# A change to a kernel

A Trainium2 kernel in raw Bass. Each change is traced through the code before it is run; then its result is given, and at the end why.

## The inputs

The reference program's inputs, by name, type and shape:

~~~text
x: float32 [8, 256, 256]
cond_256: float32 [8, 64]
L0_cond_Wq: float32 [256, 256]
L0_cond_Wk: float32 [256, 256]
L0_cond_Wv: float32 [256, 256]
L0_cond_Wo: float32 [256, 256]
L0_cond_g1w: float32 [256, 64]
L0_cond_g1b: float32 [256]
L0_cond_b1w: float32 [256, 64]
L0_cond_b1b: float32 [256]
L0_cond_g2w: float32 [256, 64]
L0_cond_g2b: float32 [256]
L0_cond_b2w: float32 [256, 64]
L0_cond_b2b: float32 [256]
L0_cond_gate_w: float32 [1024, 256]
L0_cond_hid_w: float32 [1024, 256]
L0_cond_out_w: float32 [256, 1024]
~~~

## The kernel

This version passes the check below. Parts that the changes do not touch are left out, as marked.

~~~python
from contextlib import ExitStack
import concourse.bass as bass
from concourse import mybir
F32 = mybir.dt.float32
F32R = mybir.dt.float32r
I32 = mybir.dt.int32
ALU = mybir.AluOpType
ACT = mybir.ActivationFunctionType
AX = mybir.AxisListType
P = 128
B, T, D = 8, 256, 256
HEADS, DH = 16, 16
HIDDEN = 1024
DT = 64
KT = D // P
TT = T // P
HT = HIDDEN // P
SLOTS = HEADS // 2
GROUPS = 4
CHUNKS = 8
EPS = 1e-6
QSCALE = 1.0 / 4.0
# ... lines 23 to 29 stand in the diff
NEWTON_STEPS = 3 + 4 * NEWTONS
class Step:
    def __init__(self, i, parity, looped):
        self.i, self.parity, self.looped = i, parity, looped
        inside = (lambda b: True) if looped else (lambda b: 0 <= b < B)
        self.a = i + 2 if inside(i + 2) else None
# ... lines 36 to 39 left out
        self.first = not looped and i == -2
    def at(self, i):
        return not self.looped and self.i == i
def steps(engine, emit):
    for i in range(-2, LOOP_FROM):
        emit(Step(i, i % 2, False))
    with engine.Fori(LOOP_FROM // 2, LOOP_TO // 2) as pair:
        for u in range(2):
            emit(Step(pair * 2 + u, u, True))
    for i in range(LOOP_TO, B + 2):
        emit(Step(i, i % 2, False))
F_START = 1
STORE_START = 16
def layer_kernel(nc, x_t, cond_t, cond_w, cond_b, w_attn, w_gate, w_hid, w_out, consts, score_rows, out_t):
    ctx = ExitStack()
    with ctx:
# ... lines 56 to 61 left out
        x_sb = sb("x_sb", [P, KT, B * T])
# ... lines 63 to 65 left out
        ident, rows_lo, rows_hi = const_sb[:, 0:P], const_sb[:, P:P + 1], const_sb[:, P + 1:P + 2]
# ... lines 67 to 80 left out
        norm_sq = norm_y = norm_x
        h_hi, h_lo = sb("h_hi", [P, 2, KT, T], F32R), sb("h_lo", [P, 2, KT, T], F32R)
        g_hi, g_lo = sb("g_hi", [P, KT, T], F32R), sb("g_lo", [P, KT, T], F32R)
        qk = sb("qk", [P, KT, 4, T], F32R)
        Q_HI, Q_LO, K_HI, K_LO = range(4)
        stack = [sb(f"stack{n}", [P, SLOTS, 2, T], F32R) for n in range(2)]
        v_aug = [sb(f"v_aug{n}", [P, TT, 2, SLOTS, 32]) for n in range(2)]
        m_raw = sb("m_raw", [P, TT, 2, SLOTS])
        m_split = sb("m_split", [P, TT, 2, 2, SLOTS], F32R)
        m_rows = sb("m_rows", [32, T])
        probs = sb("probs", [P, 2, 2, 2, T])
        on_hi, on_lo = sb("on_hi", [P, 2, T], F32R), sb("on_lo", [P, 2, T], F32R)
        s_pack = sb("s_pack", [P, 2, T])
        o_norm = s_pack
# ... lines 95 to 98 left out
        act_f, s_bcast, x1 = place(0, 0, 4), place(0, 4, 2), place(0, 6, 2)
        resid = raw[1][:, 0:4 * T].rearrange("p (b a t) -> p b a t", b=2, t=T)
        y_sb, o_pack = place(1, 4, 2), place(1, 6, 2)
        th, o_part, s_part = place(2, 0, 2), place(2, 2, 2), place(2, 4, 2)
        s_recip = s_part
        s_ps = pb("s_ps", [P, 2, 2, T])
        st_ps = pb("st_ps", [P, 2, 2, T])
        o_ps = pb("o_ps", [P, 2, 2, T])
        dense = [pb(f"dense{n}", [P, 2, T]) for n in range(2)]
        x_loaded = [sem(f"x_loaded{n}") for n in range(3)]
        cond_loaded, const_loaded, score_rows_loaded = sem("cond_loaded"), sem("const_loaded"), sem("score_rows_loaded")
# ... lines 110 to 114 left out
        squares = [sem(f"squares{n}") for n in range(2)]
# ... lines 116 to 122 left out
        norm_hi = [sem(f"norm_hi{n}") for n in range(2)]
        norm_lo = [sem(f"norm_lo{n}") for n in range(2)]
        q_done, k_done, v_done = sem("q_done"), sem("k_done"), sem("v_done")
        qk_hi_ready, qk_lo_ready, v_ready = sem("qk_hi_ready"), sem("qk_lo_ready"), sem("v_ready")
        stack_loaded = [sem(f"stack_loaded{n}") for n in range(GROUPS)]
        scores_done, maxed, m_hi_ready, m_split_ready = sem("scores_done"), sem("maxed"), sem("m_hi_ready"), sem("m_split_ready")
        m_turned, m_rows_ready, m_loaded = sem("m_turned"), sem("m_rows_ready"), sem("m_loaded")
        scores_t_done, exp_done, pv_done = sem("scores_t_done"), sem("exp_done"), sem("pv_done")
        o_parts_ready, o_packed, s_spread, s_inverted, o_normed = (
            sem("o_parts_ready"), sem("o_packed"), sem("s_spread"), sem("s_inverted"), sem("o_normed"))
        on_hi_ready, on_lo_ready = sem("on_hi_ready"), sem("on_lo_ready")
        wo_done, x1_ready, resid_ready = sem("wo_done"), sem("x1_ready"), sem("resid_ready")
        f1_done, tanh_ready, silu_ready, act_ready = sem("f1_done"), sem("tanh_ready"), sem("silu_ready"), sem("act_ready")
        act_hi_ready, act_lo_ready, f2_done, y_ready, y_stored = (
            sem("act_hi_ready"), sem("act_lo_ready"), sem("f2_done"), sem("y_ready"), sem("y_stored"))
# ... lines 138 to 143 left out
        def tokens(b):
            return bass.ds(b * T, T)
        def norm_buffer_free(engine, st, n):
            if n == 0 and (st.looped or st.a >= 2):
                engine.wait_ge(v_done, st.a - 1)
# ... lines 149 to 152 left out
        def _(sp):
            def load_x(n, lo, hi):
                sp.dma_start(x_sb[:, :, lo * T:hi * T], x_t[:, :, lo * T:hi * T]).then_inc(x_loaded[n], 16)
            load_x(0, 0, 1)
            for counts in (act_ready, act_hi_ready, act_lo_ready, y_ready):
                sp.sem_inc(counts, F_START)
            sp.sem_inc(y_stored, STORE_START)
# ... lines 160 to 170 left out
            def stack_group(st, g):
                if st.c is not None:
                    sp.wait_ge(scores_t_done, CHUNKS * st.c + 2 * g + 2)
                if st.first and g == 0:
                    sp.wait_ge(filled, FILLS)
                if g == 0:
                    sp.wait_ge(qk_lo_ready, 2 * (st.a + 1))
                dst = stack[st.parity]
                sp.dma_start(dst[3:P:4, 2 * g:2 * g + 2, 0, :].bitcast(F32), zero_rows[:, :].unsqueeze(1).broadcast_to([32, 2, T])).then_inc(stack_loaded[g], 16)
                for sl in range(2):
                    slot = 2 * g + sl
                    j = slot % 4
                    src = qk[32 * j:32 * j + 32, slot // 4, :, :].bitcast(F32)
                    for r, pair in enumerate((src[:, Q_HI:K_HI + 1:2, :], src[:, Q_LO:K_HI + 1, :], src[:, Q_HI:K_LO + 1:3, :])):
                        sp.dma_start(dst[r:P:4, slot, :, :].bitcast(F32), pair).then_inc(stack_loaded[g], 16)
            def emit(st):
# ... lines 187 to 189 left out
                if st.s is not None:
                    sp.wait_ge(m_rows_ready, st.s + 1)
                    sp.dma_start(stack[1 - st.parity][3:P:4, :, 0, :].bitcast(F32),
                                 m_rows[:, :].unsqueeze(1).broadcast_to([32, SLOTS, T])).then_inc(m_loaded, 16)
# ... lines 194 to 199 left out
                if st.f is not None:
                    sp.wait_ge(y_ready, F_START + st.f + 1)
                    sp.dma_start(out_t[:, :, tokens(st.f)], y_sb).then_inc(y_stored, 16)
            steps(sp, emit)
            sp.wait_ge(y_stored, STORE_START + 16 * B)
        @block.tensor
        def _(pe):
# ... lines 207 to 232 left out
            def stats(st, n, b):
                d = dense_bank(st, STAT1 if n == 0 else STAT2)
                pe.wait_ge(square_sums[n], b + 1)
                product(d[:, 0, :], [(mean_w[:, :], norm_sum[n][:, :])]).then_inc(stats_done[n], 1)
# ... lines 237 to 243 left out
            def values(st):
                d = dense_bank(st, VV)
                h = 1 - st.parity
                for t in range(TT):
                    tok = slice(t * P, t * P + P)
                    last = product(d[:, t, :], three(lambda k: h_hi[:, h, k, tok], lambda k: h_lo[:, h, k, tok],
                                                     lambda k: attn_hi[:, k, 2 * D:3 * D], lambda k: attn_lo[:, k, 2 * D:3 * D],
                                                     range(KT)))
                last.then_inc(v_done, 1)
            def scores(st, chunk):
                g, half = chunk // 2, chunk % 2
                if half == 0:
                    pe.wait_ge(stack_loaded[g], 16 * STACK_DMAS * (st.s + 1))
                pe.wait_ge(maxed, CHUNKS * st.s + chunk)
                buf = stack[1 - st.parity]
                for sl in range(2):
                    for par in range(2):
                        win = slice(64 * par, 64 * par + 64)
                        last = product(s_ps[:, par, sl, :], [(buf[win, 2 * g + sl, 0, half * P:half * P + P],
                                                              buf[win, 2 * g + sl, 1, :])])
                last.then_inc(scores_done, 1)
            def scores_t(st, chunk):
                g, half = chunk // 2, chunk % 2
                if chunk == 0:
                    pe.wait_ge(m_loaded, 16 * (st.c + 1))
                pe.wait_ge(exp_done, CHUNKS * st.c + chunk)
                buf = stack[st.parity]
                for sl in range(2):
                    for par in range(2):
                        win = slice(64 * par, 64 * par + 64)
                        last = product(st_ps[:, par, sl, :], [(buf[win, 2 * g + sl, 1, half * P:half * P + P],
                                                               buf[win, 2 * g + sl, 0, :])])
                last.then_inc(scores_t_done, 1)
            def probs_v(st, chunk):
                g, half = chunk // 2, chunk % 2
                if chunk == 0:
                    pe.wait_ge(v_ready, 2 * (st.c + 1))
                    pe.wait_ge(o_packed, 2 * st.c)
                pe.wait_ge(exp_done, CHUNKS * st.c + chunk + 1)
                for j in range(4):
                    last = nc.tensor.matmul(o_ps[32 * j:32 * j + 32, g // 2, g % 2, :],
                                            v_aug[st.parity][:, half, g % 2, 4 * (g // 2) + j, :],
                                            probs[:, chunk % 2, j % 2, j // 2, :], start=(half == 0), stop=(half == 1))
                last.then_inc(pv_done, 1)
            def max_rows(st):
                d = dense_bank(st, MT)
                pe.wait_ge(m_split_ready, st.s + 1)
                for t in range(TT):
                    lhs = m_split[:, t, :, :, :].rearrange("p a b s -> p (a b s)").bitcast(F32)
                    last = product(d[0:32, 0, t * P:t * P + P], [(lhs, ident)])
                last.then_inc(m_turned, 1)
            def out_proj(st):
                d = dense_bank(st, WO)
                pe.wait_ge(on_hi_ready, st.n + 1)
                pe.wait_ge(on_lo_ready, st.n + 1)
                for m in range(KT):
                    last = product(d[:, m, :], three(columns(attn_hi, 3 * D + m * P), columns(attn_lo, 3 * D + m * P),
                                                     lambda k: on_hi[:, k, :], lambda k: on_lo[:, k, :], range(2)))
                last.then_inc(wo_done, 1)
            def ffn_up(st, m, unit):
                d = dense_bank(st, unit)
                if m == 0:
                    pe.wait_ge(norm_hi[1], st.f + 1)
                    pe.wait_ge(norm_lo[1], st.f + 1)
                for half, (hi, lo) in enumerate(((gate_hi, gate_lo), (hid_hi, hid_lo))):
                    last = product(d[:, half, :], three(columns(hi, m * P), columns(lo, m * P),
                                                        lambda k: g_hi[:, k, :], lambda k: g_lo[:, k, :], range(KT)))
                last.then_inc(f1_done, 1)
            down = {}
            def ffn_down(st, part):
                if part == 0:
                    down["bank"] = dense_bank(st, F2)
                if part < 2:
                    pe.wait_ge(act_hi_ready, F_START + HT * st.f + 4 * (part + 1))
                    pe.wait_ge(act_lo_ready, F_START + HT * st.f + 4 * (part + 1))
# ... lines 319 to 324 left out
                if part == 3:
                    last.then_inc(f2_done, 1)
            pe.wait_ge(cond_loaded, 16 * 3)
            for n in range(4 * KT):
                last = product(s_ps[:, 0, 0, n * B:n * B + B], [(cw_sb[:, n // KT, (n % KT) * P:(n % KT) * P + P], ct_sb[:, :])])
            last.then_inc(gb_product, 1)
            pe.wait_ge(filled, FILLS)
            pe.wait_ge(const_loaded, 16)
            def emit(st):
                A, S, C, N, F = (b is not None for b in (st.a, st.s, st.c, st.n, st.f))
# ... lines 335 to 371 stand in the diff
                        pe.wait_ge(w_lo_done[ATTN], 1)
# ... lines 373 to 434 stand in the diff
            act.dma_start(ct_sb[:, :], cond_t).then_inc(cond_loaded, 16)
            act.dma_start(cw_sb[:, :, :], cond_w).then_inc(cond_loaded, 16)
            act.dma_start(cb_sb[:, :], cond_b).then_inc(cond_loaded, 16)
            act.dma_start(const_sb[:, :], consts).then_inc(const_loaded, 16)
            def split_hi(w):
                act.wait_ge(w_loaded[w], 16)
                nc.scalar.activation(w_hi_sb[w][:, :, :], raw_view(w), ACT.Copy).then_inc(w_hi_done[w], 1)
            def norm_round(st, n, b):
                dst = h_hi[:, st.parity, :, :] if n == 0 else g_hi[:, :, :]
                act.wait_ge(norm_ready[n], 2 * (b + 1))
                norm_buffer_free(act, st, n)
                nc.scalar.activation(dst, norm_y[n][:, :, :], ACT.Copy).then_inc(norm_hi[n], 1)
            def exps(st, chunk):
                act.wait_ge(scores_t_done, CHUNKS * st.c + chunk + 1)
                if chunk >= 2 or st.looped or st.c > 0:
                    act.wait_ge(pv_done, CHUNKS * st.c + chunk - 1)
                nc.scalar.activation(probs[:, chunk % 2, :, :, :], st_ps[:, :, :, :], ACT.Exp).then_inc(exp_done, 1)
            def tanh(st, m):
                act.wait_ge(f1_done, HT * st.f + m + 1)
                act.wait_ge(act_ready, F_START + HT * st.f + max(m - 1, 0))
                bank = dense[UP_UNITS[m] % 2]
                nc.scalar.activation(th[:, m % 2, :], bank[:, 0, :], ACT.Tanh, scale=0.5).then_inc(tanh_ready, 1)
# ... lines 457 to 481 stand in the diff
                    exps(st, 1)
# ... lines 483 to 545 stand in the diff
                    split_hi(HID)
                    split_hi(OUT)
            steps(act, emit)
        @block.vector
        def _(dve):
            def split_lo(w):
                dve.wait_ge(w_hi_done[w], 1)
                nc.vector.tensor_tensor(w_lo_sb[w][:, :, :], raw_view(w), w_hi_sb[w][:, :, :].bitcast(F32),
                                        ALU.subtract).then_inc(w_lo_done[w], 1)
            def stats_turn(st, n, b):
                bank = (STAT1 if n == 0 else STAT2) % 2
                dve.wait_ge(stats_done[n], b + 1)
                dve.wait_ge(newton_step[n], NEWTON_STEPS * b)
                nc.vector.transpose(norm_tr[n][:, :, :].rearrange("p a c -> p (a c)"), dense[bank][:, 0, :]) \
                    .then_inc(stats_turned[n], 1)
                dve.wait_ge(stats_turned[n], b + 1)
                nc.vector.tensor_scalar(newton[n][:, 3, :], norm_tr[n][:, :, 0], EPS, None, ALU.add).then_inc(newton_step[n], 1)
                dve.wait_ge(newton_step[n], NEWTON_STEPS * b + 1)
                nc.vector.tensor_scalar(newton[n][:, 0, :], newton[n][:, 3, :], -0.5, None, ALU.mult).then_inc(newton_step[n], 1)
                nc.vector.tensor_scalar(newton[n][:, 1, :].bitcast(I32), newton[n][:, 3, :].bitcast(I32), -0.5, RSQRT_MAGIC,
                                        ALU.mult, ALU.add).then_inc(newton_step[n], 1)
            def normalise(st, n, b):
# ... lines 568 to 572 left out
                dve.wait_ge(norm_hi[n], b)
                dve.wait_ge(norm_lo[n], b)
                src = x_sb[:, :, tokens(b)] if n == 0 else x1[:, :, :]
                nc.vector.tensor_tensor(norm_x[n][:, :, :], src, norm_inv[:, :].unsqueeze(1).broadcast_to([P, KT, T]),
                                        ALU.mult).then_inc(x_scaled[n], 1)
                dve.wait_ge(x_scaled[n], b + 1)
                for k in range(KT):
                    scale = gb[:, (2 * n) * KT + k, bass.ds(b, 1)]
                    shift = gb[:, (2 * n + 1) * KT + k, bass.ds(b, 1)]
                    nc.vector.tensor_scalar(norm_y[n][:, k, :], norm_x[n][:, k, :], scale, shift, ALU.mult, ALU.add) \
                        .then_inc(norm_ready[n], 1)
            def maxima(st, chunk):
                g, half = chunk // 2, chunk % 2
                dve.wait_ge(scores_done, CHUNKS * st.s + chunk + 1)
                nc.vector.tensor_reduce(m_raw[:, half, :, 2 * g:2 * g + 2], s_ps[:, :, :, :], AX.X, ALU.max).then_inc(maxed, 1)
            def gated(st, m):
                bank = UP_UNITS[m] % 2
                dve.wait_ge(tanh_ready, HT * st.f + m + 1)
                nc.vector.scalar_tensor_tensor(th[:, m % 2, :], th[:, m % 2, :], 1.0, dense[bank][:, 0, :], ALU.add, ALU.mult) \
                    .then_inc(silu_ready, 1)
                dve.wait_ge(silu_ready, HT * st.f + m + 1)
                dve.wait_ge(act_hi_ready, F_START + HT * st.f + max(m - 3, 0))
                dve.wait_ge(act_lo_ready, F_START + HT * st.f + max(m - 3, 0))
                nc.vector.tensor_tensor(act_f[:, m % 4, :], th[:, m % 2, :], dense[bank][:, 1, :], ALU.mult) \
                    .then_inc(act_ready, 1)
# ... lines 598 to 603 stand in the diff
            dve.wait_ge(cond_loaded, 16 * 3)
            nc.vector.tensor_tensor(gb[:, :, :], s_ps[:, 0, 0, 0:4 * KT * B].rearrange("p (a b) -> p a b", b=B),
                                    cb_sb[:, :].unsqueeze(2).broadcast_to([P, 4 * KT, B]), ALU.add).then_inc(gb_ready, 1)
            dve.wait_ge(gb_ready, 1)
            for n in range(3):
                dve.wait_ge(x_loaded[n], 16)
# ... lines 610 to 707 stand in the diff
                    split_lo(HID)
                    split_lo(OUT)
            steps(dve, emit)
        @block.gpsimd
        def _(pool):
            for n in range(2):
                nc.gpsimd.memset(v_aug[n][:, :, :, :, :], 1.0).then_inc(filled, 1)
# ... lines 715 to 718 left out
            def square_x(a):
                pool.wait_ge(norm_hi[0], a)
                pool.wait_ge(norm_lo[0], a)
                nc.gpsimd.tensor_tensor(norm_sq[0][:, :, :], x_sb[:, :, tokens(a)], x_sb[:, :, tokens(a)], ALU.mult) \
                    .then_inc(squares[0], 1)
                add_squares(0, a)
            def add_squares(n, b):
                pool.wait_ge(squares[n], b + 1)
                pool.wait_ge(stats_done[n], b)
                nc.gpsimd.tensor_tensor(norm_sum[n][:, :], norm_sq[n][:, 0, :], norm_sq[n][:, 1, :], ALU.add) \
                    .then_inc(square_sums[n], 1)
            def newtons(n, b):
                v_half, y, w = (newton[n][:, k, :] for k in range(3))
                step = 3
                for _ in range(NEWTONS):
                    for op in (lambda: nc.gpsimd.tensor_tensor(w, y, y, ALU.mult),
                               lambda: nc.gpsimd.tensor_tensor(w, w, v_half, ALU.mult),
                               lambda: nc.gpsimd.tensor_tensor(w, w, three_halves[:, :], ALU.add),
                               lambda: nc.gpsimd.tensor_tensor(y, y, w, ALU.mult)):
                        pool.wait_ge(newton_step[n], NEWTON_STEPS * b + step)
                        op().then_inc(newton_step[n], 1)
                        step += 1
            def norm_rest(st, n, b):
                hi, lo = (h_hi[:, st.parity], h_lo[:, st.parity]) if n == 0 else (g_hi, g_lo)
                pool.wait_ge(norm_hi[n], b + 1)
                norm_buffer_free(pool, st, n)
                nc.gpsimd.tensor_tensor(lo[:, :, :], norm_y[n][:, :, :], hi[:, :, :].bitcast(F32), ALU.subtract) \
                    .then_inc(norm_lo[n], 1)
            def act_rest(st, m):
# ... lines 748 to 753 stand in the diff
                    for w in range(4):
                        pool.wait_ge(w_lo_done[w], 1)
                if A:
                    square_x(st.a)
                    newtons(0, st.a)
# ... lines 759 to 789 stand in the diff
           L0_cond_g2w, L0_cond_g2b, L0_cond_b2w, L0_cond_b2b, L0_cond_gate_w, L0_cond_hid_w, L0_cond_out_w):
    import numpy as np
    import concourse.bacc as bacc
    from concourse.bass_utils import run_bass_kernel_spmd
    def contraction_major(w_t, tiles):
        return np.ascontiguousarray(w_t.reshape(tiles, P, -1).transpose(1, 0, 2))
    w = {k: np.asarray(v) for k, v in dict(q=L0_cond_Wq, k=L0_cond_Wk, v=L0_cond_Wv, o=L0_cond_Wo).items()}
    wv = w["v"].T.reshape(D, 2, 2, 4, DH).transpose(0, 2, 1, 3, 4).reshape(D, D)
    wo = w["o"].T.reshape(2, 2, 4, DH, D).transpose(0, 2, 1, 3, 4).reshape(D, D)
# ... lines 799 to 801 left out
    rows = np.arange(P) % 32 < DH
# ... lines 803 to 825 left out
~~~

## The check

Each version is built for the chip and then run in the instruction-level simulator with its race detector on. The run must end, and the outputs must be finite and agree with the reference within bounds. A version can fail by a data race, a semaphore race, a deadlock, NaN or inf, wrong values, a read of memory that it has not written, or a refusal by the build. The simulator fills memory that was never written with NaN and refuses most reads of bytes that still belong to an earlier tile.

## Change 1, to the kernel above

~~~diff
--- before.py
+++ after.py
@@ -23,7 +23,7 @@
 LOOP_FROM, LOOP_TO = 2, 6
 STACK_DMAS = 7
 RSQRT_MAGIC = float(0x5F3759DF)
-F1A, STAT1, F1B, F1C, F1D, QQ, KK, WO, F1E, F1F, VV, F1G, F1H, STAT2, MT, F2 = range(16)
+F1A, STAT1, F1B, F1C, F1D, VV, F1E, WO, QQ, KK, STAT2, F1F, F1G, F1H, MT, F2 = range(16)
 UP_UNITS = (F1A, F1B, F1C, F1D, F1E, F1F, F1G, F1H)
 FILLS = 5
 NEWTONS = 3
@@ -335,37 +335,50 @@
                 if st.at(1):
                     for w in (GATE, HID, OUT):
                         pe.wait_ge(w_lo_done[w], 1)
-                if C:
-                    scores_t(st, 0)
-                if F:
-                    ffn_up(st, 0, F1A)
-                if A:
-                    stats(st, 0, st.a)
                 if S:
                     if st.at(-1):
                         pe.wait_ge(gb_ready, 1)
                         pe.wait_ge(score_rows_loaded, 32)
                     scores(st, 0)
+                if F:
+                    ffn_up(st, 0, F1A)
+                if C:
+                    scores_t(st, 0)
+                if A:
+                    stats(st, 0, st.a)
+                if F:
+                    ffn_up(st, 1, F1B)
                 if C:
                     probs_v(st, 0)
-                if F:
-                    ffn_up(st, 1, F1B)
                 if S:
                     scores(st, 1)
                 if C:
                     scores_t(st, 1)
                 if F:
                     ffn_up(st, 2, F1C)
+                if C:
+                    probs_v(st, 1)
+                if F:
+                    ffn_up(st, 3, F1D)
                 if S:
                     scores(st, 2)
                 if C:
-                    probs_v(st, 1)
-                if F:
-                    ffn_up(st, 3, F1D)
-                if S:
+                    scores_t(st, 2)
+                if S:
+                    values(st)
                     scores(st, 3)
                 if C:
-                    scores_t(st, 2)
+                    probs_v(st, 2)
+                if F:
+                    ffn_up(st, 4, F1E)
+                if C:
+                    scores_t(st, 3)
+                if N:
+                    out_proj(st)
+                if S:
+                    scores(st, 4)
+                if C:
+                    probs_v(st, 3)
                 if A:
                     if st.first:
                         pe.wait_ge(w_hi_done[ATTN], 1)
@@ -373,62 +386,48 @@
                     pe.wait_ge(norm_hi[0], st.a + 1)
                     pe.wait_ge(norm_lo[0], st.a + 1)
                     project(st, QQ, 0, q_done)
-                if S:
-                    scores(st, 4)
-                if C:
-                    probs_v(st, 2)
+                if C:
+                    scores_t(st, 4)
                 if A:
                     project(st, KK, D, k_done)
                 if S:
                     scores(st, 5)
                 if C:
-                    scores_t(st, 3)
-                if N:
-                    out_proj(st)
+                    probs_v(st, 4)
+                if N:
+                    stats(st, 1, st.n)
+                if F:
+                    ffn_up(st, 5, F1F)
+                if C:
+                    scores_t(st, 5)
+                if F:
+                    ffn_up(st, 6, F1G)
                 if S:
                     scores(st, 6)
                 if C:
-                    probs_v(st, 3)
-                if F:
-                    ffn_up(st, 4, F1E)
+                    probs_v(st, 5)
+                if F:
+                    ffn_up(st, 7, F1H)
+                if C:
+                    scores_t(st, 6)
+                if F:
+                    ffn_down(st, 0)
                 if S:
                     scores(st, 7)
                 if C:
-                    scores_t(st, 4)
-                if F:
-                    ffn_up(st, 5, F1F)
-                if C:
-                    probs_v(st, 4)
-                if S:
-                    values(st)
-                if F:
-                    ffn_up(st, 6, F1G)
-                if C:
-                    scores_t(st, 5)
-                if F:
-                    ffn_up(st, 7, F1H)
-                if N:
-                    stats(st, 1, st.n)
-                if C:
-                    probs_v(st, 5)
+                    probs_v(st, 6)
+                if F:
+                    ffn_down(st, 1)
+                if C:
+                    scores_t(st, 7)
+                if F:
+                    ffn_down(st, 2)
                 if S:
                     max_rows(st)
-                if F:
-                    ffn_down(st, 0)
-                if C:
-                    scores_t(st, 6)
-                if F:
-                    ffn_down(st, 1)
-                if C:
-                    probs_v(st, 6)
-                if F:
-                    ffn_down(st, 2)
-                if C:
-                    scores_t(st, 7)
+                if C:
+                    probs_v(st, 7)
                 if F:
                     ffn_down(st, 3)
-                if C:
-                    probs_v(st, 7)
             steps(pe, emit)
         @block.scalar
         def _(act):
@@ -457,25 +456,52 @@
             def act_round(st, m):
                 act.wait_ge(act_ready, F_START + HT * st.f + m + 1)
                 nc.scalar.activation(act_hi[:, m, :], act_f[:, m % 4, :], ACT.Copy).then_inc(act_hi_ready, 1)
+            def o_parts(st):
+                act.wait_ge(pv_done, CHUNKS * (st.n + 1))
+                act.wait_ge(o_normed, 2 * st.n)
+                nc.scalar.activation(o_part[:, :, :], o_ps[:, :, 0, :], ACT.Identity, scale=rows_lo).then_inc(o_parts_ready, 1)
+                nc.scalar.activation(s_part[:, :, :], o_ps[:, :, 0, :], ACT.Identity, scale=rows_hi).then_inc(o_parts_ready, 1)
+            def q_round(st):
+                for g in range(GROUPS):
+                    act.wait_ge(stack_loaded[g], 16 * STACK_DMAS * st.a)
+                act.wait_ge(q_done, st.a + 1)
+                nc.scalar.activation(qk[:, :, Q_HI, :], dense[QQ % 2][:, :, :], ACT.Copy, scale=QSCALE).then_inc(qk_hi_ready, 1)
+            def k_round(st):
+                act.wait_ge(k_done, st.a + 1)
+                nc.scalar.activation(qk[:, :, K_HI, :], dense[KK % 2][:, :, :], ACT.Copy).then_inc(qk_hi_ready, 1)
+            def o_round(st):
+                act.wait_ge(o_normed, 2 * (st.n + 1))
+                act.wait_ge(wo_done, st.n)
+                nc.scalar.activation(on_hi[:, :, :], o_norm[:, :, :], ACT.Copy).then_inc(on_hi_ready, 1)
+            def square_x1(st):
+                act.wait_ge(x1_ready, st.n + 1)
+                act.wait_ge(norm_hi[1], st.n)
+                act.wait_ge(norm_lo[1], st.n)
+                nc.scalar.activation(norm_sq[1][:, :, :], x1[:, :, :], ACT.Square).then_inc(squares[1], 1)
+            def place_v(st):
+                act.wait_ge(v_done, st.s + 1)
+                if st.looped or st.s >= 2:
+                    act.wait_ge(pv_done, CHUNKS * (st.s - 1))
+                for e in range(2):
+                    src = dense[VV % 2][:, :, P * e:P * e + P].rearrange("p t (s d) -> p t s d", d=DH)
+                    dst = v_aug[1 - st.parity][:, :, e, :, DH * e:DH * e + DH]
+                    nc.scalar.activation(dst, src, ACT.Copy).then_inc(v_ready, 1)
             def emit(st):
                 A, S, C, N, F = (b is not None for b in (st.a, st.s, st.c, st.n, st.f))
                 if st.first:
                     split_hi(ATTN)
-                if st.first:
                     act.wait_ge(const_loaded, 16)
                     act.wait_ge(filled, FILLS)
                 if st.at(1):
                     for w in range(4):
                         act.wait_ge(w_lo_done[w], 1)
                 if N:
-                    act.wait_ge(pv_done, CHUNKS * (st.n + 1))
-                    act.wait_ge(o_normed, 2 * st.n)
-                    nc.scalar.activation(o_part[:, :, :], o_ps[:, :, 0, :], ACT.Identity, scale=rows_lo).then_inc(o_parts_ready, 1)
-                    nc.scalar.activation(s_part[:, :, :], o_ps[:, :, 0, :], ACT.Identity, scale=rows_hi).then_inc(o_parts_ready, 1)
+                    o_parts(st)
+                if F:
+                    tanh(st, 0)
                 if C:
                     exps(st, 0)
                 if F:
-                    tanh(st, 0)
                     tanh(st, 1)
                     act_round(st, 0)
                 if C:
@@ -483,63 +509,49 @@
                 if F:
                     tanh(st, 2)
                     act_round(st, 1)
-                if A:
-                    norm_round(st, 0, st.a)
-                if F:
                     tanh(st, 3)
                     act_round(st, 2)
                 if C:
                     exps(st, 2)
-                if A:
-                    for g in range(GROUPS):
-                        act.wait_ge(stack_loaded[g], 16 * STACK_DMAS * st.a)
-                    act.wait_ge(q_done, st.a + 1)
-                    nc.scalar.activation(qk[:, :, Q_HI, :], dense[QQ % 2][:, :, :], ACT.Copy, scale=QSCALE).then_inc(qk_hi_ready, 1)
-                    act.wait_ge(k_done, st.a + 1)
-                    nc.scalar.activation(qk[:, :, K_HI, :], dense[KK % 2][:, :, :], ACT.Copy).then_inc(qk_hi_ready, 1)
                 if F:
                     act_round(st, 3)
-                if N:
-                    act.wait_ge(o_normed, 2 * (st.n + 1))
-                    act.wait_ge(wo_done, st.n)
-                    nc.scalar.activation(on_hi[:, :, :], o_norm[:, :, :], ACT.Copy).then_inc(on_hi_ready, 1)
+                if S:
+                    place_v(st)
+                if A:
+                    norm_round(st, 0, st.a)
+                if N:
+                    o_round(st)
+                if F:
+                    tanh(st, 4)
                 if C:
                     exps(st, 3)
-                if N:
-                    act.wait_ge(x1_ready, st.n + 1)
-                    act.wait_ge(norm_hi[1], st.n)
-                    act.wait_ge(norm_lo[1], st.n)
-                    nc.scalar.activation(norm_sq[1][:, :, :], x1[:, :, :], ACT.Square).then_inc(squares[1], 1)
-                if F:
-                    tanh(st, 4)
+                if F:
+                    act_round(st, 4)
+                if N:
+                    square_x1(st)
+                if A:
+                    q_round(st)
                 if C:
                     exps(st, 4)
+                if A:
+                    k_round(st)
                 if F:
                     tanh(st, 5)
-                    act_round(st, 4)
-                if S:
-                    act.wait_ge(v_done, st.s + 1)
-                    if st.looped or st.s >= 2:
-                        act.wait_ge(pv_done, CHUNKS * (st.s - 1))
-                    for e in range(2):
-                        src = dense[VV % 2][:, :, P * e:P * e + P].rearrange("p t (s d) -> p t s d", d=DH)
-                        dst = v_aug[1 - st.parity][:, :, e, :, DH * e:DH * e + DH]
-                        nc.scalar.activation(dst, src, ACT.Copy).then_inc(v_ready, 1)
+                if C:
+                    exps(st, 5)
                 if F:
                     tanh(st, 6)
                     act_round(st, 5)
-                if C:
-                    exps(st, 5)
-                if F:
                     tanh(st, 7)
                     act_round(st, 6)
+                if C:
+                    exps(st, 6)
+                if F:
                     act_round(st, 7)
                 if C:
-                    exps(st, 6)
+                    exps(st, 7)
                 if N:
                     norm_round(st, 1, st.n)
-                if C:
-                    exps(st, 7)
                 if st.at(-1):
                     split_hi(GATE)
                 if st.at(0):
@@ -598,6 +610,54 @@
             def invert(st, pair):
                 dve.wait_ge(s_spread, st.n + 1)
                 nc.vector.reciprocal(s_recip[:, pair, :], s_bcast[:, pair, :]).then_inc(s_inverted, 1)
+            def pack(st):
+                dve.wait_ge(o_parts_ready, 2 * (st.n + 1))
+                dve.wait_ge(on_hi_ready, st.n)
+                dve.wait_ge(on_lo_ready, st.n)
+                nc.vector.scalar_tensor_tensor(o_pack[:, :, :], o_ps[:, :, 1, :], rows_hi, o_part[:, :, :],
+                                               ALU.mult, ALU.add).then_inc(o_packed, 1)
+                nc.vector.scalar_tensor_tensor(s_pack[:, :, :], o_ps[:, :, 1, :], rows_lo, s_part[:, :, :],
+                                               ALU.mult, ALU.add).then_inc(o_packed, 1)
+            def swap_sums(st):
+                dve.wait_ge(const_loaded, 16)
+                dve.wait_ge(o_packed, 2 * (st.n + 1))
+                nc.vector.stream_shuffle(s_bcast[:, :, :], s_pack[:, :, :], [(p + DH) % 32 for p in range(32)]) \
+                    .then_inc(s_spread, 1)
+            def divide(st):
+                for pair in range(2):
+                    dve.wait_ge(s_inverted, 2 * st.n + pair + 1)
+                    nc.vector.tensor_tensor(o_norm[:, pair, :], o_pack[:, pair, :], s_recip[:, pair, :], ALU.mult) \
+                        .then_inc(o_normed, 1)
+            def q_rest(st):
+                dve.wait_ge(qk_hi_ready, 2 * st.a + 1)
+                nc.vector.scalar_tensor_tensor(qk[:, :, Q_LO, :], dense[QQ % 2][:, :, :], QSCALE,
+                                               qk[:, :, Q_HI, :].bitcast(F32), ALU.mult, ALU.subtract).then_inc(qk_lo_ready, 1)
+            def k_rest(st):
+                dve.wait_ge(qk_hi_ready, 2 * st.a + 2)
+                nc.vector.tensor_tensor(qk[:, :, K_LO, :], dense[KK % 2][:, :, :], qk[:, :, K_HI, :].bitcast(F32),
+                                        ALU.subtract).then_inc(qk_lo_ready, 1)
+            def add_x(st):
+                dve.wait_ge(wo_done, st.n + 1)
+                dve.wait_ge(squares[1], st.n)
+                dve.wait_ge(resid_ready, st.n)
+                nc.vector.tensor_tensor(x1[:, :, :], dense[WO % 2][:, :, :], x_sb[:, :, tokens(st.n)], ALU.add).then_inc(x1_ready, 1)
+            def split_maxima(st):
+                dve.wait_ge(maxed, CHUNKS * (st.s + 1))
+                dve.wait_ge(m_turned, st.s)
+                nc.vector.tensor_copy(m_split[:, :, :, 0, :], m_raw[:, :, :, :]).then_inc(m_hi_ready, 1)
+                dve.wait_ge(m_hi_ready, st.s + 1)
+                nc.vector.tensor_tensor(m_split[:, :, :, 1, :], m_raw[:, :, :, :], m_split[:, :, :, 0, :].bitcast(F32),
+                                        ALU.subtract).then_inc(m_split_ready, 1)
+            def take_max_rows(st):
+                dve.wait_ge(m_turned, st.s + 1)
+                dve.wait_ge(m_loaded, 16 * st.s)
+                nc.vector.tensor_copy(m_rows[:, :], dense[MT % 2][0:32, 0, :]).then_inc(m_rows_ready, 1)
+            def result(st):
+                dve.wait_ge(f2_done, st.f + 1)
+                dve.wait_ge(resid_ready, st.f + 1)
+                dve.wait_ge(y_stored, STORE_START + 16 * st.f)
+                nc.vector.scalar_tensor_tensor(y_sb, dense[F2 % 2][:, :, :], 0.5, resid[:, st.parity, :, :],
+                                               ALU.mult, ALU.add).then_inc(y_ready, 1)
             nc.vector.memset(mean_w[:, :], 1.0 / D).then_inc(filled, 1)
             nc.vector.memset(zero_rows[:, :], 0.0).then_inc(filled, 1)
             dve.wait_ge(gb_product, 1)
@@ -610,98 +670,67 @@
             dve.wait_ge(const_loaded, 16)
             def emit(st):
                 A, S, C, N, F = (b is not None for b in (st.a, st.s, st.c, st.n, st.f))
+                if S:
+                    maxima(st, 0)
+                if N:
+                    pack(st)
+                if F:
+                    gated(st, 0)
+                if N:
+                    swap_sums(st)
+                if A:
+                    stats_turn(st, 0, st.a)
+                if N:
+                    invert(st, 0)
+                if F:
+                    gated(st, 1)
+                if S:
+                    maxima(st, 1)
+                if F:
+                    gated(st, 2)
+                if N:
+                    invert(st, 1)
+                if F:
+                    gated(st, 3)
+                if S:
+                    maxima(st, 2)
+                if N:
+                    divide(st)
+                if A:
+                    normalise(st, 0, st.a)
+                if S:
+                    maxima(st, 3)
+                if F:
+                    gated(st, 4)
+                if N:
+                    add_x(st)
+                if S:
+                    maxima(st, 4)
+                if A:
+                    q_rest(st)
+                    k_rest(st)
+                if S:
+                    maxima(st, 5)
+                if N:
+                    stats_turn(st, 1, st.n)
+                if F:
+                    gated(st, 5)
+                    gated(st, 6)
+                if S:
+                    maxima(st, 6)
+                if F:
+                    gated(st, 7)
+                if S:
+                    maxima(st, 7)
+                    split_maxima(st)
+                if N:
+                    normalise(st, 1, st.n)
+                if S:
+                    take_max_rows(st)
+                if F:
+                    result(st)
                 if st.first:
                     split_lo(ATTN)
-                if N:
-                    dve.wait_ge(o_parts_ready, 2 * (st.n + 1))
-                    dve.wait_ge(on_hi_ready, st.n)
-                    dve.wait_ge(on_lo_ready, st.n)
-                    nc.vector.scalar_tensor_tensor(o_pack[:, :, :], o_ps[:, :, 1, :], rows_hi, o_part[:, :, :],
-                                                   ALU.mult, ALU.add).then_inc(o_packed, 1)
-                    nc.vector.scalar_tensor_tensor(s_pack[:, :, :], o_ps[:, :, 1, :], rows_lo, s_part[:, :, :],
-                                                   ALU.mult, ALU.add).then_inc(o_packed, 1)
-                    dve.wait_ge(const_loaded, 16)
-                    dve.wait_ge(o_packed, 2 * (st.n + 1))
-                    nc.vector.stream_shuffle(s_bcast[:, :, :], s_pack[:, :, :], [(p + DH) % 32 for p in range(32)]) \
-                        .then_inc(s_spread, 1)
-                if F:
-                    gated(st, 0)
-                if A:
-                    stats_turn(st, 0, st.a)
-                if S:
-                    maxima(st, 0)
-                if N:
-                    invert(st, 0)
-                if F:
-                    gated(st, 1)
-                if S:
-                    maxima(st, 1)
-                if F:
-                    gated(st, 2)
-                if S:
-                    maxima(st, 2)
-                if A:
-                    normalise(st, 0, st.a)
-                if F:
-                    gated(st, 3)
-                if S:
-                    maxima(st, 3)
-                if N:
-                    invert(st, 1)
-                    for pair in range(2):
-                        dve.wait_ge(s_inverted, 2 * st.n + pair + 1)
-                        nc.vector.tensor_tensor(o_norm[:, pair, :], o_pack[:, pair, :], s_recip[:, pair, :], ALU.mult) \
-                            .then_inc(o_normed, 1)
-                if A:
-                    dve.wait_ge(qk_hi_ready, 2 * st.a + 1)
-                    nc.vector.scalar_tensor_tensor(qk[:, :, Q_LO, :], dense[QQ % 2][:, :, :], QSCALE,
-                                                   qk[:, :, Q_HI, :].bitcast(F32), ALU.mult, ALU.subtract) \
-                    .then_inc(qk_lo_ready, 1)
-                if S:
-                    maxima(st, 4)
-                if A:
-                    dve.wait_ge(qk_hi_ready, 2 * st.a + 2)
-                    nc.vector.tensor_tensor(qk[:, :, K_LO, :], dense[KK % 2][:, :, :], qk[:, :, K_HI, :].bitcast(F32),
-                                            ALU.subtract).then_inc(qk_lo_ready, 1)
-                if S:
-                    maxima(st, 5)
-                    maxima(st, 6)
-                if N:
-                    dve.wait_ge(wo_done, st.n + 1)
-                    dve.wait_ge(squares[1], st.n)
-                    dve.wait_ge(resid_ready, st.n)
-                    nc.vector.tensor_tensor(x1[:, :, :], dense[WO % 2][:, :, :], x_sb[:, :, tokens(st.n)], ALU.add) \
-                    .then_inc(x1_ready, 1)
-                if F:
-                    gated(st, 4)
-                if S:
-                    maxima(st, 7)
-                    dve.wait_ge(maxed, CHUNKS * (st.s + 1))
-                    dve.wait_ge(m_turned, st.s)
-                    nc.vector.tensor_copy(m_split[:, :, :, 0, :], m_raw[:, :, :, :]).then_inc(m_hi_ready, 1)
-                    dve.wait_ge(m_hi_ready, st.s + 1)
-                    nc.vector.tensor_tensor(m_split[:, :, :, 1, :], m_raw[:, :, :, :], m_split[:, :, :, 0, :].bitcast(F32),
-                                            ALU.subtract).then_inc(m_split_ready, 1)
-                if F:
-                    gated(st, 5)
-                    gated(st, 6)
-                    gated(st, 7)
-                if N:
-                    stats_turn(st, 1, st.n)
-                if S:
-                    dve.wait_ge(m_turned, st.s + 1)
-                    dve.wait_ge(m_loaded, 16 * st.s)
-                    nc.vector.tensor_copy(m_rows[:, :], dense[MT % 2][0:32, 0, :]) \
-                    .then_inc(m_rows_ready, 1)
-                if N:
-                    normalise(st, 1, st.n)
-                if F:
-                    dve.wait_ge(f2_done, st.f + 1)
-                    dve.wait_ge(resid_ready, st.f + 1)
-                    dve.wait_ge(y_stored, STORE_START + 16 * st.f)
-                    nc.vector.scalar_tensor_tensor(y_sb, dense[F2 % 2][:, :, :], 0.5,
-                                                   resid[:, st.parity, :, :], ALU.mult, ALU.add) \
-                    .then_inc(y_ready, 1)
                 if st.at(-1):
                     split_lo(GATE)
                 if st.at(0):
@@ -748,6 +777,17 @@
                 pool.wait_ge(act_hi_ready, F_START + HT * st.f + m + 1)
                 nc.gpsimd.tensor_tensor(act_lo[:, m, :], act_f[:, m % 4, :], act_hi[:, m, :].bitcast(F32), ALU.subtract) \
                     .then_inc(act_lo_ready, 1)
+            def o_rest(st):
+                pool.wait_ge(on_hi_ready, st.n + 1)
+                pool.wait_ge(wo_done, st.n)
+                nc.gpsimd.tensor_tensor(on_lo[:, :, :], o_norm[:, :, :], on_hi[:, :, :].bitcast(F32), ALU.subtract) \
+                    .then_inc(on_lo_ready, 1)
+            def residual(st):
+                pool.wait_ge(x1_ready, st.n + 1)
+                if st.looped or st.n >= 2:
+                    pool.wait_ge(y_ready, F_START + st.n - 1)
+                nc.gpsimd.tensor_tensor(resid[:, 1 - st.parity, :, :], x1[:, :, :], x_sb[:, :, tokens(st.n)], ALU.add) \
+                    .then_inc(resid_ready, 1)
             def emit(st):
                 A, S, C, N, F = (b is not None for b in (st.a, st.s, st.c, st.n, st.f))
                 if st.at(1):
@@ -759,31 +799,25 @@
                 if F:
                     act_rest(st, 0)
                     act_rest(st, 1)
+                    act_rest(st, 2)
                 if A:
                     norm_rest(st, 0, st.a)
-                if F:
-                    act_rest(st, 2)
-                if N:
-                    pool.wait_ge(on_hi_ready, st.n + 1)
-                    pool.wait_ge(wo_done, st.n)
-                    nc.gpsimd.tensor_tensor(on_lo[:, :, :], o_norm[:, :, :], on_hi[:, :, :].bitcast(F32), ALU.subtract) \
-                        .then_inc(on_lo_ready, 1)
+                if N:
+                    o_rest(st)
                 if F:
                     act_rest(st, 3)
                 if N:
                     add_squares(1, st.n)
-                    pool.wait_ge(x1_ready, st.n + 1)
-                    if st.looped or st.n >= 2:
-                        pool.wait_ge(y_ready, F_START + st.n - 1)
-                    nc.gpsimd.tensor_tensor(resid[:, 1 - st.parity, :, :], x1[:, :, :], x_sb[:, :, tokens(st.n)], ALU.add) \
-                        .then_inc(resid_ready, 1)
                 if F:
                     act_rest(st, 4)
+                if N:
+                    residual(st)
+                    newtons(1, st.n)
+                if F:
                     act_rest(st, 5)
                     act_rest(st, 6)
                     act_rest(st, 7)
                 if N:
-                    newtons(1, st.n)
                     norm_rest(st, 1, st.n)
             steps(pool, emit)
 def kernel(x, cond_256, L0_cond_Wq, L0_cond_Wk, L0_cond_Wv, L0_cond_Wo, L0_cond_g1w, L0_cond_g1b, L0_cond_b1w, L0_cond_b1b,
~~~

### Trace

1. Hunks in order.
 - Unit table: new numbering, so the `dense` bank (unit % 2) changes for several units. VV is 5, F1E 6, WO 7, QQ 8, KK 9, STAT2 10, F1F 11, F1G 12, F1H 13, MT 14, F2 15.
 - PE `emit`, two hunks: new order. `values` moves before `scores(3)`, `out_proj` before QQ, and `max_rows` after `ffn_down(2)`.
 - ACT helpers: `o_parts`, `q_round`, `k_round`, `o_round`, `square_x1`, `place_v` hold the former inline bodies. ACT `emit` is reordered.
 - DVE helpers: `pack`, `swap_sums`, `divide`, `q_rest`, `k_rest`, `add_x`, `split_maxima`, `take_max_rows`, `result`.
 - DVE `emit`: a new block is placed before `if st.first: split_lo(ATTN)`, and the old block after it is removed. `w_lo_done` and `qk_hi_ready` are concerned.
 - Pool: `o_rest` and `residual` are helpers. `act_rest(2)` comes before `norm_rest`, and `newtons(1)` comes earlier.

2. Unit table. PE issues F1A 0, STAT1 1, F1B 2, F1C 3, F1D 4, VV 5, F1E 6, WO 7, QQ 8, KK 9, STAT2 10, F1F 11, F1G 12, F1H 13, F2 15, MT 14. Only MT and F2 are out of numeric order. MT uses bank 0 and F2 bank 1, so each bank still sees ascending units: bank 0 gets ..., 10, 12, 14 and bank 1 gets ..., 11, 13, 15. Readers use the same names: `dense[QQ % 2]`, `dense[KK % 2]`, `dense[WO % 2]`, `UP_UNITS[m] % 2`. The waits in `dense_bank` are left out, so its reuse counts cannot be checked. The printed readers agree with the printed writers.

3. Does `values` at its earlier place read settled operands? At step i it reads `h_hi[:, 1 - parity]`, batch s = i+1. PE passed `norm_hi[0] >= st.a + 1` and the same for `norm_lo[0]` at step i-1, where a was i+1. For s = 0 that is step -2, before `project(QQ)`. The present step's `norm_round` writes the other parity, behind `v_done >= st.a - 1`. `place_v` waits `v_done >= st.s + 1` and, from s = 2, `pv_done >= 8 * (s - 1)`, which covers batch s-2, the last user of that `v_aug` buffer. This closes.

4. The first step of every engine, by hand. `steps` begins at i = -2: a = 0, while s = -1, c = -2, n = -3 and f = -4 are outside 0..7, so only A is true (the printed line gives a; the others follow the batch offsets used by the code). `st.first` is true.
 - Pool: `square_x(0)` waits on `norm_hi[0] >= 0`, passes, then `add_squares(0, 0)`, then `newtons(0, 0)` after DVE's three steps.
 - PE: `stats(st, 0, 0)` waits on `square_sums[0] >= 1`, which is met, and increments `stats_done[0]`.
 - DVE: `stats_turn(st, 0, 0)` raises `newton_step[0]` to 3, and Pool continues to 15. `normalise(st, 0, 0)` raises `norm_ready[0]` to 2.
 - ACT: `split_hi(ATTN)` gives `w_hi_done[ATTN]` = 1, then `norm_round` gives `norm_hi[0]` = 1.
 - Pool: `norm_rest` gives `norm_lo[0]` = 1.
 Up to here every wait is met.

5. Next on PE comes the A block: `if st.first: pe.wait_ge(w_hi_done[ATTN], 1)`, then `pe.wait_ge(w_lo_done[ATTN], 1)`, then the norm waits, then `project(st, QQ, 0, q_done)`. Who raises `w_lo_done[ATTN]`? Only `split_lo`, through `nc.vector.tensor_tensor(w_lo_sb[w]..., ALU.subtract).then_inc(w_lo_done[w], 1)` on DVE. The printed call for ATTN is the one in DVE `emit` under `if st.first`. Its place relative to DVE's A work is the question.

6. DVE at i = -2, in new program order: `stats_turn`, `normalise`, then `if A: q_rest(st); k_rest(st)`, then nothing for S, N or F, and only afterwards `if st.first: split_lo(ATTN)`. `q_rest` starts with `dve.wait_ge(qk_hi_ready, 2 * st.a + 1)`, that is 1. Could something else already have raised `qk_hi_ready` to 1? Its increments are in `q_round` and `k_round` on ACT. `sp.sem_inc` primes only `act_ready`, `act_hi_ready`, `act_lo_ready`, `y_ready` and `y_stored`.

7. ACT at i = -2: `norm_round`, then `q_round`. The `stack_loaded[g] >= 0` waits pass, then comes `act.wait_ge(q_done, st.a + 1)`, that is 1. `q_done` is raised by PE's `project(QQ)`, which stands behind `w_lo_done[ATTN] >= 1`. The cycle is: DVE `q_rest` needs ACT `q_round`; that needs PE `project(QQ)`; that needs DVE `split_lo(ATTN)`, queued after `q_rest`. An engine's stream is consumed in program order and a wait holds what follows it; the Trainium skill (the overview page) gives each engine its own instruction stream, synchronised only through semaphores. Nothing lets `split_lo` pass `q_rest`. In the earlier text `split_lo(ATTN)` stood first in `emit`, ahead of every A wait, so this chain was open there.

8. Remaining places, briefly.
 - ACT: `tanh(0)` before `exps(0)` needs `f1_done`. PE issues `ffn_up(0)` after `scores(0)`, and that waits on `maxed >= 8s`, met by the prior step. This closes.
 - DVE `pack` after `maxima(0)`: PE `scores(0)` waits on nothing of `pack`. This closes.
 - PE `probs_v(0)` needs `o_packed >= 2c`, supplied by `pack` for n = c-1 after `o_parts`, whose `pv_done >= 8 * (n + 1)` is the prior step's. This closes.
 - PE `max_rows` between `ffn_down(2)` and `ffn_down(3)`: DVE `split_maxima` comes before `take_max_rows`, and `result` waits on `f2_done` after both. `normalise(1)` between them depends on Pool's `newtons(1)`, which follows `residual`. This closes.
 - Pool `residual` waits on `y_ready >= F_START + n - 1`, batches up to n-2 = f-1, stored in the prior step. This closes.

9. Can a race come before the stop? In step -2 the work ahead of the blocked waits is the same statistics and normalise chain, each handover with its own wait (`stats_turned`, `newton_step`, `norm_ready`, `norm_hi`). The ATTN split is never reached, so it can conflict with nothing.

10. Weighing. The cycle of steps 5 to 7 lies in the first step, rests only on printed lines and holds on every schedule. No other examined place gives a fault ahead of it. The forecast is that the version will stop with PE on `w_lo_done[ATTN]`, ACT on `q_done` and DVE on `qk_hi_ready`.

Verdict before the run: it deadlocks (chance of passing: 2 in 100).

### Result

The version deadlocked.

~~~text
DeadlockException: Deadlock detected!
simulate(): machine quiescent with 26 timeline(s) still parked — deadlock:
  core 0 I-2621: parked on SemWait { wait: SyncWait { sync_type: semaphore, id: 142, ant_name: Some("q_done"), wait_mode: sem_ge_imm, wait_value: Some(1), wait_reg: None }, receive_overhead_ns: 8 }
  core 0 I-3322: parked on SemWait { wait: SyncWait { sync_type: semaphore, id: 145, ant_name: Some("qk_hi_ready"), wait_mode: sem_ge_imm, wait_value: Some(1), wait_reg: None }, receive_overhead_ns: 7 }
  core 0 I-357: parked on SemWait { wait: SyncWait { sync_type: semaphore, id: 115, ant_name: Some("w_lo_done0"), wait_mode: sem_ge_imm, wait_value: Some(1), wait_reg: None }, receive_overhead_ns: 12 }
[cut]
~~~

## Trying a fix

Steps 5 to 7 already found this cycle: `q_done` >= 1 is ACT's wait in `q_round`, `qk_hi_ready` >= 1 is DVE's in `q_rest`, and `w_lo_done0` >= 1 is PE's for ATTN. The message is cut after these three. `split_lo(ATTN)` has to precede DVE's `q_rest`.

~~~diff
--- before.py
+++ after.py
@@ -671,4 +671,6 @@
             def emit(st):
                 A, S, C, N, F = (b is not None for b in (st.a, st.s, st.c, st.n, st.f))
+                if st.first:
+                    split_lo(ATTN)
                 if S:
                     maxima(st, 0)
@@ -730,6 +732,4 @@
                 if F:
                     result(st)
-                if st.first:
-                    split_lo(ATTN)
                 if st.at(-1):
                     split_lo(GATE)
~~~

`split_lo(ATTN)` now waits only on `w_hi_done[ATTN]`, which ACT's first work supplies, so PE reaches `project(QQ)` and the cycle opens. The split still runs once, so no count changes. The later GATE, HID and OUT splits precede step 1, where their products are first awaited. The printed orders show no further cycle; the left-out `dense_bank` waits under the new numbering are the main remaining risk. Chance of passing: 87 in 100.

The patched version passed the check.

The pass confirms that the early `split_lo(ATTN)` opens the first step, and that the `dense_bank` waits left open in the forecast stop nothing in this check; the patched version was not run on a chip. The patch cures the fault. It gives up the late place of the split, so in step -2 DVE's statistics wait behind ACT's `split_hi(ATTN)`. By the printed waits, any place before `q_rest(st)` would open the cycle.

## Why change 1 failed

The deciding rule comes from the code's waits and the Trainium skill's overview: each engine has its own instruction stream, synchronised only through semaphores. Before the change, the same call at the head of DVE's `emit` protected these lines. The debugging-hangs page of the Trainium skill lists unsatisfiable semaphore waits as a cause of kernel hangs, so a chip would hang too (not run).

The trace in hindsight. The forecast before the run was right, and by the real cause; steps 5 to 7 decided it. Step 2 left the reuse counts of `dense_bank` open because its waits are left out. Step 4 took the batch offsets other than a from the use of the code, since those lines are left out. The trace named no second fault, and the run of the patched version showed none. That version keeps the new unit table, PE order and helpers, so for this check its pass settles the doubt in step 2 and bears out the closings of steps 3 and 8; it settles nothing about a chip.

To carry over. When one-time set-up work moves within an engine's queue, follow its semaphore through the other engines, starting in the step that first needs it, and check that no earlier wait on the same queue depends on that set-up.
